# A change to a kernel

A Trainium2 kernel in raw Bass. Each change is traced through the code before it is run; then its result is given, and at the end why.

## The kernel

This version passes the check below. Parts that the changes do not touch are left out, as marked.

~~~python
import concourse.bass as bass
from concourse import mybir
from contextlib import ExitStack
P = 128
GROUP = 16
HIDDEN = 32
KERNELS = 4
CHUNKS = 7
RING = 2 * CHUNKS
BANKS = 7
X_SCALE = 256.0
W_TOP = 2.0 ** 15
GN_EPS = 1e-5
BN_EPS = 1e-5
def columns(ct):
# ... lines 16 to 18 left out
    at, where = 0, {}
    for name, n in sizes:
        where[name] = (at, at + n)
        at += n
    return where, at
class Turn:
    def __init__(self, engine, i):
        self.engine, self.i, self.known = engine, i, {}
    def at(self, per_turn, c):
        if isinstance(self.i, int):
            return self.i * per_turn + c
        if per_turn not in self.known:
            self.known[per_turn] = self.engine.snap(self.i * per_turn)
        return self.known[per_turn] + c
def build(nc, x, wt, par, out):
    f32, f16 = mybir.dt.float32, mybir.dt.float16
    ALU, ACT, AX = mybir.AluOpType, mybir.ActivationFunctionType, mybir.AxisListType
    B, C, HW = x.shape
    CT = C // P
    COLS = HW // CHUNKS
    TURNS = B // 2
    HEADS = 2 * CT + KERNELS
    where, n_par = columns(CT)
    x_d = x.rearrange("b (t p) n -> b p t n", p=P)
    out_d = out.rearrange("b (t p) n -> b p t n", p=P)
    ctx = ExitStack()
    with ctx:
        def sb(name, shape, dt=f32):
            return ctx.enter_context(nc.sbuf_tensor(name, shape, dt))
        def sem(name):
            return ctx.enter_context(nc.semaphore(name))
        xs = sb("x_ring", [P, RING, CT, COLS])
        xn = sb("x_norm", [P, 2, CT, COLS])
        xhi = sb("x_hi", [P, 2, CT, COLS], f16)
        xlo = sb("x_lo", [P, 2, CT, COLS], f16)
        y = sb("y", [P, 2, CT, COLS])
        w = sb("weight", [P, KERNELS, CT, C])
        mix = sb("mixed_weight", [P, CT, C])
        whi = sb("w_hi", [P, 2, CT, C], f16)
        wlo = sb("w_lo", [P, 2, CT, C], f16)
        pa = sb("params", [P, n_par])
        ones = sb("ones", [P, P])
        bst = sb("chunk_stats", [P, 2, CT, CHUNKS, 6])
# ... lines 62 to 74 left out
        tmp = sb("newton", [P, CT])
        rstd = sb("rstd", [P, CT])
        nscale = sb("norm_scale", [P, 2, CT])
        nbias = sb("norm_bias", [P, 2, CT])
        pooled = sb("pooled", [P, CT])
        fcp = sb("fc_pooled", [P, CT, HIDDEN])
        fcs = sb("fc_sums", [P, HIDDEN])
        hid = sb("hidden", [P, HIDDEN])
        prod = sb("head_products", [P, HEADS, HIDDEN])
        z = sb("logits", [P, HEADS])
        kmax = sb("kernel_max", [P, 1])
        ez = sb("exp_logits", [P, HEADS])
        sig = sb("sigmoids", [P, 2 * CT])
        ksum = sb("kernel_sum", [P, 1])
        katt = sb("kernel_att", [P, KERNELS])
        catt = sb("channel_att_scaled", [P, CT])
        oscale = sb("out_scale", [P, 2, CT])
        V36 = CT + HIDDEN
        v_all = sb("bn_vars", [P, V36])
        ln_all = sb("bn_ln", [P, V36])
        r_all = sb("bn_guess", [P, V36])
        t_all = sb("bn_newton", [P, V36])
        rs_all = sb("bn_rstd", [P, V36])
# ... lines 98 to 104 stand in the diff
        wscale = sb("weight_scale", [P, 1])
        unscale = sb("weight_unscale", [P, 1])
        acc = [ctx.enter_context(nc.psum_tensor(f"product_{k}", [P, 512], f32)) for k in range(BANKS)]
# ... lines 108 to 118 stand in the diff
        stats_done = sem("stats_done")
        wsum_ready = sem("wsum_ready")
        catt_ready = sem("catt_ready")
        first_w_ready = sem("first_w_ready")
        wtop_ready = sem("wtop_ready")
        const_ready = sem("const_ready")
        means_ready = sem("means_ready")
        mv_clear = sem("mv_clear")
        var_ready = sem("var_ready")
        norm_ready = sem("norm_ready")
        pooled_ready = sem("pooled_ready")
        logits_ready = sem("logits_ready")
        att_ready = sem("att_ready")
        mix_ready = sem("mix_ready")
        first_mix_ready = sem("first_mix_ready")
        wlo_ready = sem("wlo_ready")
        lo_ready = sem("lo_ready")
        add_done = sem("add_done")
        ln_ready = sem("ln_ready")
        guess_ready = sem("guess_ready")
        exp_ready = sem("exp_ready")
        mix0_ready = sem("mix0_ready")
        whi_ready = sem("whi_ready")
        abs_done = sem("abs_done")
        first_whi_ready = sem("first_whi_ready")
# ... lines 144 to 187 stand in the diff
                if t == CT - 1:
                    ins.then_inc(xn_ready, 1)
# ... lines 190 to 200 stand in the diff
            def guess(turn, b):
                act.wait_ge(var_ready, turn.at(2, b + 1))
                nc.scalar.activation(ln[:, :], ve[:, :], ACT.Ln).then_inc(ln_ready, 1)
                act.wait_ge(ln_ready, turn.at(2, b + 2))
                nc.scalar.activation(r0[:, :], ln[:, :], ACT.Exp, scale=-0.5).then_inc(guess_ready, 1)
            def exponentials(turn, b):
                act.wait_ge(logits_ready, turn.at(2, b + 1))
                nc.scalar.activation(ez[:, :], z[:, :], ACT.Exp, scale=-1.0).then_inc(exp_ready, 1)
            def first_mix(turn, b):
                act.wait_ge(att_ready, turn.at(2, b + 1))
                if b or not isinstance(turn.i, int):
                    act.wait_ge(wlo_ready, turn.at(2, b))
                nc.scalar.activation(mix[:, :, :], w[:, 0], ACT.Copy, scale=katt[:, 0:1]).then_inc(mix0_ready, 1)
            def split_weight(turn, b):
                act.wait_ge(mix_ready, turn.at(2, b))
# ... lines 216 to 271 stand in the diff
        def _(dve):
            done = [0]
            def step(ins):
                done[0] += 1
                ins.then_inc(order, 1)
            def after(turn):
                dve.wait_ge(order, turn.at(2 * STEPS, done[0]))
            STEPS = 31 + CT
            def stats(turn, f, t):
                if t == 0:
                    dve.wait_ge(chunk_in[f % RING], turn.at(16, 16 * (f // RING + 1)))
                ins = nc.vector.bn_stats(bst[:, f // CHUNKS % 2, t, f % CHUNKS], xs[:, f % RING, t])
                if t == CT - 1:
                    ins.then_inc(stats_done, 1)
            def split(turn, f):
                dve.wait_ge(hi_ready, turn.at(RING, f + 1))
                nc.vector.tensor_tensor(xlo[:, f % 2], xn[:, f % 2], xhi[:, f % 2], ALU.subtract).then_inc(lo_ready, 1)
            def add(turn, s, half):
                dve.wait_ge(evac_done, turn.at(4 * RING, BANKS + 4 * s + 2 * half + 2))
                two = slice(2 * half, 2 * half + 2)
                nc.vector.tensor_tensor(xs[:, s, two], xs[:, s, two], y[:, s % 2, two], ALU.add).then_inc(add_done, 1)
            def newton(turn, r, guess_, v, t):
                step(nc.vector.tensor_tensor(t, guess_, guess_, ALU.mult))
                after(turn)
                step(nc.vector.tensor_tensor(t, t, v, ALU.mult))
                after(turn)
                step(nc.vector.tensor_scalar(t, t, -0.5, 1.5, ALU.mult, ALU.add))
                after(turn)
                step(nc.vector.tensor_tensor(r, guess_, t, ALU.mult))
                after(turn)
            def stats_complete(turn, b):
                dve.wait_ge(stats_done, turn.at(RING, CHUNKS * (b + 1)))
            def channel_means(turn, b):
                for t in range(CT):
                    ins = nc.vector.bn_aggr(mv[:, t], bst[:, b % 2, t].rearrange("p c k -> p (c k)"))
                ins.then_inc(means_ready, 1)
            def halves(tile):
                return tile.rearrange("p (g c) -> p g c", c=GROUP)
            def group_mean(turn, b):
                dve.wait_ge(means_ready, turn.at(2, b + 1))
                step(nc.vector.transpose(turned[:, :], mv[:, :, :].rearrange("p t k -> p (t k)")))
                after(turn)
                step(nc.vector.reduce_sum(group_sum[:, 0], halves(turned[:, :]), AX.X))
                after(turn)
                step(nc.vector.tensor_scalar(back[:, 0], group_sum[:, 0].unsqueeze(2).to_broadcast([P, SQ // GROUP, GROUP]),
                                             1.0 / GROUP, None, ALU.mult))
                after(turn)
            def group_var(turn, b):
                step(nc.vector.tensor_tensor(away[:, :], turned[:, :], back[:, 0].rearrange("p g c -> p (g c)"), ALU.subtract))
                after(turn)
                step(nc.vector.tensor_tensor(spread[:, :], away[:, :], away[:, :], ALU.mult))
# ... lines 323 to 331 left out
                nc.vector.scalar_tensor_tensor(out=ve[:, :], in0=grouped[:, 0, 0:CT, 1], scalar=GN_EPS,
                                               in1=grouped[:, 1, 0:CT, 0], op0=ALU.add,
                                               op1=ALU.add).then_inc(var_ready, 1)
                step(nc.vector.tensor_tensor(dev[:, :], mv[:, 0:CT, 0], grouped[:, 0, 0:CT, 0], ALU.subtract))
                step(nc.vector.tensor_copy(gm[:, :], grouped[:, 0, 0:CT, 0]))
            def norms(turn, b):
                u = b % 2
                dve.wait_ge(guess_ready, turn.at(2, b + 2))
# ... lines 340 to 343 left out
                nc.vector.scalar_tensor_tensor(out=nbias[:, u], in0=gm[:, :], scalar=-1.0, in1=nscale[:, u],
                                               op0=ALU.mult, op1=ALU.mult).then_inc(norm_ready, 1)
# ... lines 346 to 348 left out
                nc.vector.tensor_reduce(fcs[:, :], fcp[:, :, :].rearrange("p t a -> p a t"), AX.X,
                                        ALU.add).then_inc(pooled_ready, 1)
            def logits(turn, b):
                dve.wait_ge(hid_done, turn.at(2, b + 1))
# ... lines 353 to 355 left out
                after(turn)
                step(nc.vector.tensor_tensor(hid[:, :], hid[:, :], p_("abn_b"), ALU.add))
                after(turn)
                step(nc.vector.scalar_tensor_tensor(out=prod[:, :, :],
                                                    in0=hid[:, :].unsqueeze(1).to_broadcast([P, HEADS, HIDDEN]),
                                                    scalar=0.0, in1=p_("heads").rearrange("p (j a) -> p j a", a=HIDDEN),
                                                    op0=ALU.max, op1=ALU.mult))
                after(turn)
                step(nc.vector.tensor_reduce(z[:, :], prod[:, :, :], AX.X, ALU.add))
                after(turn)
                step(nc.vector.tensor_tensor(z[:, :], z[:, :], p_("head_bias"), ALU.add))
                after(turn)
                step(nc.vector.reduce_max(kmax[:, :], z[:, 2 * CT:HEADS], AX.X))
                after(turn)
                nc.vector.tensor_scalar(z[:, 2 * CT:HEADS], z[:, 2 * CT:HEADS], kmax[:, 0:1], -1.0,
                                        ALU.subtract, ALU.mult).then_inc(logits_ready, 1)
            def attentions(turn, b):
                dve.wait_ge(exp_ready, turn.at(2, b + 1))
                step(nc.vector.tensor_scalar(sig[:, :], ez[:, 0:2 * CT], 1.0, None, ALU.add))
                step(nc.vector.reduce_sum(ksum[:, :], ez[:, 2 * CT:HEADS], AX.X))
                after(turn)
                step(nc.vector.reciprocal(sig[:, :], sig[:, :]))
                step(nc.vector.reciprocal(ksum[:, :], ksum[:, :]))
                after(turn)
                nc.vector.tensor_scalar(katt[:, :], ez[:, 2 * CT:HEADS], ksum[:, 0:1], None,
                                        ALU.mult).then_inc(att_ready, 1)
            def scaled_attentions(turn, b):
                after(turn)
                step(nc.vector.tensor_tensor(oscale[:, b % 2], sig[:, CT:2 * CT], inv[:, :], ALU.mult))
                return nc.vector.tensor_scalar(catt[:, :], sig[:, 0:CT], wscale[:, 0:1], None, ALU.mult)
            def mix_kernel(turn, b, k):
                if k == 1:
                    dve.wait_ge(att_ready, turn.at(2, b + 1))
                    dve.wait_ge(mix0_ready, turn.at(2, b + 1))
                else:
                    after(turn)
                ins = nc.vector.scalar_tensor_tensor(out=mix[:, :, :], in0=w[:, k], scalar=katt[:, k:k + 1],
                                                     in1=mix[:, :, :], op0=ALU.mult, op1=ALU.add)
                if k == KERNELS - 1:
                    ins.then_inc(mix_ready, 1)
                else:
                    step(ins)
            def split_weight(turn, b, t):
                if t == 0:
                    dve.wait_ge(mix_ready, turn.at(2, b))
                dve.wait_ge(whi_ready, turn.at(2 * CT, CT * b + t + 1))
                ins = nc.vector.scalar_tensor_tensor(out=wlo[:, b % 2, t], in0=mix[:, t], scalar=catt[:, t:t + 1],
                                                     in1=whi[:, b % 2, t], op0=ALU.mult, op1=ALU.subtract)
                if t == CT - 1:
                    ins.then_inc(wlo_ready, 1)
# ... lines 406 to 425 stand in the diff
            stats_complete(start, 0)
# ... lines 427 to 483 stand in the diff
            step(nc.vector.reciprocal(wscale[:, :], wall[:, :]))
            step(nc.vector.tensor_scalar(unscale[:, :], wall[:, :], 1.0 / (W_TOP * X_SCALE), None, ALU.mult))
            after(start)
# ... lines 487 to 499 stand in the diff
                near, far = CHUNKS * (u + 1), CHUNKS * (u + 2)
# ... lines 501 to 549 stand in the diff
                pe.wait_ge(pooled_ready, turn.at(2, b + 1))
                nc.tensor.matmul(hid_p, ones[:, :], fcs[:, :], start=True, stop=True).then_inc(hid_done, 1)
            start = Turn(pe, 0)
            pe.wait_ge(params_in, 16)
            pe.wait_ge(const_ready, 1)
            hidden(start, 0)
            pe.wait_ge(wsum_ready, 1)
            nc.tensor.matmul(top_row, wsum1[:, 0:1], p_("ident"), start=True, stop=True).then_inc(top_moved, 1)
            pe.wait_ge(wtop_ready, 1)
            nc.tensor.matmul(top_all, ones[0:1, :], wtop[0:1, 0:1], start=True, stop=True).then_inc(top_moved, 1)
            def product(turn, s, o):
                k = 4 * s + o
                u = s // CHUNKS
                if o == 0:
# ... lines 564 to 571 stand in the diff
                for t in range(CT):
                    hi, lo = xhi[:, s % 2, t], xlo[:, s % 2, t]
                    nc.tensor.matmul(bank, whi[:, u, t, cols], hi, start=(t == 0), stop=False)
# ... lines 575 to 590 stand in the diff
           L0_conv_fl_w, L0_conv_fl_b, L0_conv_kn_w, L0_conv_kn_b, L0_conv_weight, L0_conv_bn_g, L0_conv_bn_b,
           L0_conv_bn_m, L0_conv_bn_v):
    import numpy as np
    import concourse.bacc as bacc
    from concourse.bass_utils import run_bass_kernel_spmd
    x = np.asarray(x)
    B, C, H, W = x.shape
    CT = C // P
    where, n_par = columns(CT)
    f = np.float32
    par = np.zeros((P, n_par), f)
    def put(name, a):
        a = np.asarray(a)
        lo, hi = where[name]
        par[:, lo:hi] = a.reshape(-1, hi - lo)
    def by_channel(a):
        a = np.asarray(a)
        return np.swapaxes(a.reshape(CT, P, *a.shape[1:]), 0, 1)
# ... lines 609 to 620 left out
    wt = np.ascontiguousarray(np.asarray(L0_conv_weight).reshape(KERNELS, C, CT, P).transpose(3, 0, 2, 1))
    nc = bacc.Bacc("TRN2", target_bir_lowering=False, num_devices=1)
    arrays = {"x": np.ascontiguousarray(x.reshape(B, C, H * W)), "wt": wt, "par": par}
    args = [nc.dram_tensor(n, a.shape, mybir.dt.from_np(a.dtype), kind="ExternalInput").ap() for n, a in arrays.items()]
    out = nc.dram_tensor("out", (B, C, H * W), mybir.dt.float32, kind="ExternalOutput").ap()
    build(nc, *args, out)
    r = run_bass_kernel_spmd(nc, [arrays], core_ids=[0])
    return r.results[0]["out"].reshape(B, C, H, W)
~~~

## The check

Each version is built for the chip and then run in the instruction-level simulator with its race detector on. The run must end, and the outputs must be finite and agree with the reference within bounds. A version can fail by a data race, a semaphore race, a deadlock, NaN or inf, wrong values, a read of memory that it has not written, or a refusal by the build. The simulator fills memory that was never written with NaN and refuses most reads of bytes that still belong to an earlier tile.

## Change 1, to the kernel above

~~~diff
--- before.py
+++ after.py
@@ -98,7 +98,7 @@
         inv = sb("bn_scale", [P, CT])
         arow = sb("abn_scale", [P, HIDDEN])
         obias = sb("out_bias", [P, CT])
-        wsum = sb("weight_abs_sums", [P, KERNELS])
+        wsum = sb("weight_abs_sums", [P, 2 * KERNELS])
         wsum1 = sb("weight_abs_sum", [P, 1])
         wtop = sb("weight_top", [1, 1])
         wall = sb("weight_top_all", [P, 1])
@@ -108,11 +108,15 @@
         small = ctx.enter_context(nc.psum_tensor("small", [P, 512], f32))
         hid_p = small[:, 256:256 + HIDDEN]
         top_row, top_all = small[0:1, 64:64 + P], small[:, 200:201]
-        y_free = y[:, :, :, :].rearrange("p a t n -> p (a t n)")[:, 0:CT * C]
+        HALF_W = CT // 2 * C
+        y_free = y[:, :, :, :].rearrange("p a t n -> p (a t n)")
+        xhi0 = whi[:, 1].rearrange("p t c -> p (t c)")[:, 0:CT * COLS].rearrange("p (t n) -> p t n", t=CT)
+        xlo0 = wlo[:, 1].rearrange("p t c -> p (t c)")[:, 0:CT * COLS].rearrange("p (t n) -> p t n", t=CT)
+        xn0 = y[:, 1]
         def p_(name):
             return pa[:, where[name][0]:where[name][1]]
         params_in = sem("params_in")
-        weight_in = [sem(f"weight_in_{k}") for k in range(KERNELS)]
+        weight_in = [sem(f"weight_in_{j}") for j in range(2 * KERNELS)]
         chunk_in = [sem(f"chunk_in_{k}") for k in range(RING)]
         chunk_out = [sem(f"chunk_out_{k}") for k in range(RING)]
         order = sem("vector_order")
@@ -144,44 +148,68 @@
         xn_ready = sem("xn_ready")
         hi_ready = sem("hi_ready")
         evac_done = sem("evac_done")
+        bn_order = sem("bn_order")
+        bn_vars_ready = sem("bn_vars_ready")
+        bn_guess_ready = sem("bn_guess_ready")
+        bn_ready = sem("bn_ready")
+        xn0_ready = sem("xn0_ready")
+        first_hi_ready = sem("first_hi_ready")
+        first_mix0_ready = sem("first_mix0_ready")
+        half_in = [sem(f"half_in_{h}") for h in range(2)]
+        tail_biased = sem("tail_biased")
+        tail_done = [sem(f"tail_done_{t}") for t in range(CT)]
+        tail_out = [sem(f"tail_out_{t}") for t in range(CT)]
         mm_done = sem("mm_done")
         top_moved = sem("top_moved")
         hid_done = sem("hid_done")
         block = ctx.enter_context(nc.Block())
         NORM_AHEAD, SPLIT_AHEAD = 2, 1
+        EARLY_ADDS = 6
         @block.sync
         def _(sp):
             def load(b, slot):
                 n = slot % CHUNKS
                 sp.dma_start(xs[:, slot], x_d[b, :, :, n * COLS:(n + 1) * COLS]).then_inc(chunk_in[slot], 16)
-            sp.dma_start(pa[:, :], par).then_inc(params_in, 16)
             for slot in range(RING):
-                if slot == CHUNKS + 2:
-                    for k in range(KERNELS):
-                        sp.dma_start(w[:, k], wt[:, k]).then_inc(weight_in[k], 16)
+                if slot == CHUNKS:
+                    sp.dma_start(pa[:, :], par).then_inc(params_in, 16)
+                    for j in range(2 * KERNELS):
+                        k, half = divmod(j, 2)
+                        two = slice(half * CT // 2, (half + 1) * CT // 2)
+                        sp.dma_start(w[:, k, two], wt[:, k, two]).then_inc(weight_in[j], 16)
                 load(slot // CHUNKS, slot)
-            def body(i, last):
+            def body(i, last, first=False):
                 turn = Turn(sp, i)
-                for s in range(RING):
+                for s in range(RING - 1 if last else RING):
                     n = s % CHUNKS
                     b = 2 * i + s // CHUNKS
-                    sp.wait_ge(add_done, turn.at(2 * RING, 4 + 2 * (s + 1)))
+                    if first and s < EARLY_ADDS:
+                        for h in range(2):
+                            sp.wait_ge(half_in[h], 16 * (s + 1))
+                    else:
+                        sp.wait_ge(add_done, turn.at(2 * RING, 4 + 2 * (s + 1)))
                     sp.dma_start(out_d[b, :, :, n * COLS:(n + 1) * COLS], xs[:, s]).then_inc(chunk_out[s], 16)
                     if not last:
                         sp.wait_ge(chunk_out[s], turn.at(16, 16))
                         load(b + 2, s)
-            with sp.Fori(0, TURNS - 1) as i:
+            body(0, False, True)
+            with sp.Fori(1, TURNS - 1) as i:
                 body(i, False)
             body(TURNS - 1, True)
+            for t in range(CT):
+                sp.wait_ge(tail_done[t], 1)
+                sp.dma_start(out_d[B - 1, :, t, (CHUNKS - 1) * COLS:], xs[:, RING - 1, t]).then_inc(tail_out[t], 16)
             for s in range(RING):
-                sp.wait_ge(chunk_out[s], 16 * TURNS)
+                sp.wait_ge(chunk_out[s], 16 * (TURNS if s < RING - 1 else TURNS - 1))
+            for t in range(CT):
+                sp.wait_ge(tail_out[t], 16)
         @block.scalar
         def _(act):
-            def norm(turn, f, t):
+            def norm(turn, f, t, fresh=False):
                 u = f // CHUNKS % 2
                 if t == 0:
                     act.wait_ge(norm_ready, turn.at(2, f // CHUNKS + 1))
-                    if f >= 2 or not isinstance(turn.i, int):
+                    if not fresh:
                         act.wait_ge(lo_ready, turn.at(RING, f - 1))
                 ins = nc.scalar.activation(xn[:, f % 2, t], xs[:, f % RING, t], ACT.Identity,
                                            bias=nbias[:, u, t:t + 1], scale=nscale[:, u, t:t + 1])
@@ -190,11 +218,14 @@
             def split(turn, f):
                 act.wait_ge(xn_ready, turn.at(RING, f + 1))
                 nc.scalar.activation(xhi[:, f % 2], xn[:, f % 2], ACT.Copy).then_inc(hi_ready, 1)
-            def evacuate(turn, s, t):
+            def evacuate(turn, s, t, first):
                 k = 4 * s + t
                 u = s // CHUNKS
                 act.wait_ge(mm_done, turn.at(4 * RING, k + 1))
-                if t % 2 == 0:
+                if first and s < 2 + EARLY_ADDS:
+                    if s >= 2 and t % 2 == 0:
+                        act.wait_ge(half_in[t // 2], 16 * (s - 1))
+                elif t % 2 == 0:
                     act.wait_ge(add_done, turn.at(2 * RING, 2 * s + t // 2 + 1))
                 nc.scalar.activation(y[:, s % 2, t], acc[k % BANKS][:, 0:COLS], ACT.Identity,
                                      bias=obias[:, t:t + 1], scale=oscale[:, u, t:t + 1]).then_inc(evac_done, 1)
@@ -216,56 +247,104 @@
                 for t in range(CT):
                     nc.scalar.activation(whi[:, b % 2, t], mix[:, t], ACT.Copy,
                                          scale=catt[:, t:t + 1]).then_inc(whi_ready, 1)
+            def top(j):
+                k, half = divmod(j, 2)
+                two = slice(half * CT // 2, (half + 1) * CT // 2)
+                act.wait_ge(weight_in[j], 16)
+                if j > 2:
+                    act.wait_ge(abs_done, j - 2)
+                room = y_free[:, j % 3 * HALF_W:(j % 3 + 1) * HALF_W].rearrange("p (t n) -> p t n", n=C)
+                nc.scalar.activation(room, w[:, k, two], ACT.Abs, accum_out=wsum[:, j:j + 1]).then_inc(abs_done, 1)
+            def first_hi(s, t):
+                if s == 0 and t == 0:
+                    act.wait_ge(norm_ready, 1)
+                nc.scalar.activation(xhi0[:, t] if s == 0 else xhi[:, 1, t], xs[:, s, t], ACT.Identity,
+                                     bias=nbias[:, 0, t:t + 1], scale=nscale[:, 0, t:t + 1]).then_inc(first_hi_ready, 1)
+            def mix_first(o):
+                cols = slice(o * P, (o + 1) * P)
+                if o == 1:
+                    act.wait_ge(att_ready, 1)
+                nc.scalar.activation(mix[:, :, cols], w[:, 0, :, cols], ACT.Copy,
+                                     scale=katt[:, 0:1]).then_inc(first_mix0_ready, 1)
+            def weight_hi(o):
+                cols = slice(o * P, (o + 1) * P)
+                if o == 0:
+                    act.wait_ge(catt_ready, 1)
+                act.wait_ge(first_mix_ready, o + 1)
+                for t in range(CT):
+                    nc.scalar.activation(whi[:, 0, t, cols], mix[:, t, cols], ACT.Copy,
+                                         scale=catt[:, t:t + 1]).then_inc(first_whi_ready, 1)
             act.preload_act_table_set("natural_log_exp_and_others")
             act.sem_inc(evac_done, BANKS)
+            act.sem_inc(ln_ready, 1)
+            act.sem_inc(guess_ready, 1)
+            act.sem_inc(whi_ready, CT)
+            act.sem_inc(mix0_ready, 1)
+            act.sem_inc(xn_ready, 1)
+            act.sem_inc(hi_ready, 2)
             start = Turn(act, 0)
-            act.wait_ge(const_ready, 2)
-            nc.scalar.activation(ln_all[:, :], v_all[:, :], ACT.Ln).then_inc(ln_ready, 1)
-            act.wait_ge(ln_ready, 1)
-            nc.scalar.activation(r_all[:, :], ln_all[:, :], ACT.Exp, scale=-0.5).then_inc(guess_ready, 1)
+            act.wait_ge(bn_vars_ready, 1)
+            nc.scalar.activation(ln_all[:, :], v_all[:, :], ACT.Ln).then_inc(bn_guess_ready, 1)
+            act.wait_ge(bn_guess_ready, 1)
+            nc.scalar.activation(r_all[:, :], ln_all[:, :], ACT.Exp, scale=-0.5).then_inc(bn_guess_ready, 1)
+            top(0)
+            top(1)
             guess(start, 0)
+            for j in range(2, 6):
+                top(j)
+            first_hi(0, 0)
+            exponentials(start, 0)
+            top(6)
+            top(7)
+            for t in range(1, CT):
+                first_hi(0, t)
+            mix_first(1)
+            weight_hi(0)
+            mix_first(2)
+            first_hi(1, 0)
+            first_hi(1, 1)
+            weight_hi(1)
+            first_hi(1, 2)
+            first_hi(1, 3)
+            mix_first(3)
+            weight_hi(2)
+            norm(start, 1, 0, True)
+            norm(start, 1, 1, True)
+            weight_hi(3)
+            norm(start, 1, 2, True)
+            norm(start, 1, 3, True)
             for t in range(CT):
-                norm(start, 0, t)
-            split(start, 0)
-            for k in range(KERNELS):
-                act.wait_ge(weight_in[k], 16)
-                if k:
-                    act.wait_ge(abs_done, k)
-                nc.scalar.activation(y_free, w[:, k], ACT.Abs, accum_out=wsum[:, k:k + 1]).then_inc(abs_done, 1)
-                if k == 0:
-                    exponentials(start, 0)
-                if k == 1:
-                    first_mix(start, 0)
-            for t in range(CT):
-                norm(start, 1, t)
-            act.wait_ge(catt_ready, 1)
-            for o in range(CT):
-                cols = slice(o * P, (o + 1) * P)
-                act.wait_ge(first_mix_ready, o + 1)
-                for t in range(CT):
-                    ins = nc.scalar.activation(whi[:, 0, t, cols], mix[:, t, cols], ACT.Copy, scale=catt[:, t:t + 1])
-                    ins.then_inc(whi_ready if o == 0 else first_whi_ready, 1)
-            def body(i, last):
+                norm(start, 2, t, True)
+            split(start, 2)
+            def body(i, last, first=False):
                 turn = Turn(act, i)
+                early = {"guess": (3, 3), "exp": (4, 2), "mix": (4, 2), "split": (5, 3)}
+                usual = {"guess": (3, 0), "exp": (4, 0), "mix": (4, 1), "split": (5, 2)}
                 for s in range(RING):
                     n, b = s % CHUNKS, s // CHUNKS + 1
                     prepare = not (last and b == 2)
+                    at = early if first and b == 1 else usual
                     for t in range(CT):
-                        if t == 0 and not (last and s + SPLIT_AHEAD >= RING):
+                        if t == 0 and not (first and s < 2) and not (last and s + SPLIT_AHEAD >= RING):
                             split(turn, s + SPLIT_AHEAD)
-                        evacuate(turn, s, t)
-                        if not (last and s + NORM_AHEAD >= RING):
+                        if not (last and s == RING - 1):
+                            evacuate(turn, s, t, first)
+                        if last and s == RING - 2:
+                            nc.scalar.activation(xs[:, s + 1, t], xs[:, s + 1, t], ACT.Identity,
+                                                 bias=obias[:, t:t + 1]).then_inc(tail_biased, 1)
+                        if not (first and s == 0) and not (last and s + NORM_AHEAD >= RING):
                             norm(turn, s + NORM_AHEAD, t)
                         if prepare:
-                            if (n, t) == (3, 0):
+                            if (n, t) == at["guess"]:
                                 guess(turn, b)
-                            if (n, t) == (4, 0):
+                            if (n, t) == at["exp"]:
                                 exponentials(turn, b)
-                            if (n, t) == (4, 1):
+                            if (n, t) == at["mix"]:
                                 first_mix(turn, b)
-                            if (n, t) == (5, 2):
+                            if (n, t) == at["split"]:
                                 split_weight(turn, b)
-            with act.Fori(0, TURNS - 1) as i:
+            body(0, False, True)
+            with act.Fori(1, TURNS - 1) as i:
                 body(i, False)
             body(TURNS - 1, True)
         @block.vector
@@ -406,20 +485,9 @@
                 else:
                     step(ins)
             start = Turn(dve, 0)
-            dve.sem_inc(add_done, 4)
+            dve.sem_inc(add_done, 4 + 2 * EARLY_ADDS)
             nc.vector.memset(mv[:, :, :], 0.0).then_inc(mv_clear, 1)
             nc.vector.memset(ones[:, :], 1.0).then_inc(const_ready, 1)
-            dve.wait_ge(params_in, 16)
-            nc.vector.tensor_scalar(v_all[:, :], pa[:, where["bn_v"][0]:where["abn_v"][1]], BN_EPS, None,
-                                    ALU.add).then_inc(const_ready, 1)
-            dve.wait_ge(guess_ready, 1)
-            newton(start, rs_all[:, :], r_all[:, :], v_all[:, :], t_all[:, :])
-            step(nc.vector.tensor_tensor(inv[:, :], p_("bn_g"), rs_all[:, 0:CT], ALU.mult))
-            step(nc.vector.tensor_tensor(arow[:, :], p_("abn_g"), rs_all[:, CT:V36], ALU.mult))
-            after(start)
-            step(nc.vector.tensor_tensor(obias[:, :], p_("bn_m"), inv[:, :], ALU.mult))
-            after(start)
-            step(nc.vector.tensor_tensor(obias[:, :], p_("bn_b"), obias[:, :], ALU.subtract))
             for f in range(CHUNKS):
                 for t in range(CT):
                     stats(start, f, t)
@@ -427,57 +495,49 @@
             dve.wait_ge(mv_clear, 1)
             channel_means(start, 0)
             group_mean(start, 0)
-            for t in range(CT):
-                stats(start, CHUNKS, t)
             group_var(start, 0)
-            stats(start, CHUNKS + 1, 0)
             norms(start, 0)
-            stats(start, CHUNKS + 1, 1)
-            stats(start, CHUNKS + 1, 2)
+            dve.wait_ge(bn_ready, 1)
             logits(start, 0)
-            stats(start, CHUNKS + 1, 3)
             attentions(start, 0)
-            split(start, 0)
-            def first_mix(o):
+            def add_kernel(o, k):
                 cols = slice(o * P, (o + 1) * P)
+                if k == 1 and o:
+                    dve.wait_ge(first_mix0_ready, o)
+                else:
+                    after(start)
                 if o == 0:
-                    dve.wait_ge(att_ready, 1)
-                    dve.wait_ge(mix0_ready, 1)
-                for k in range(1, KERNELS):
-                    if k > 1:
-                        after(start)
-                    if o == 0:
-                        dve.wait_ge(weight_in[k], 16)
-                    ins = nc.vector.scalar_tensor_tensor(out=mix[:, :, cols], in0=w[:, k, :, cols],
-                                                         scalar=katt[:, k:k + 1], in1=mix[:, :, cols],
-                                                         op0=ALU.mult, op1=ALU.add)
-                    if k == KERNELS - 1:
-                        ins.then_inc(first_mix_ready, 1)
-                    else:
-                        step(ins)
+                    for half in range(2):
+                        dve.wait_ge(weight_in[2 * k + half], 16)
+                ins = nc.vector.scalar_tensor_tensor(out=mix[:, :, cols], in0=w[:, k, :, cols],
+                                                     scalar=katt[:, k:k + 1], in1=mix[:, :, cols],
+                                                     op0=ALU.mult, op1=ALU.add)
+                if k == KERNELS - 1:
+                    ins.then_inc(first_mix_ready, 1)
+                else:
+                    step(ins)
             def first_split(o):
                 cols = slice(o * P, (o + 1) * P)
                 dve.wait_ge(first_mix_ready, o + 1)
                 for t in range(CT):
-                    if o == 0:
-                        dve.wait_ge(whi_ready, t + 1)
-                    else:
-                        dve.wait_ge(first_whi_ready, CT * (o - 1) + t + 1)
-                    ins = nc.vector.scalar_tensor_tensor(out=wlo[:, 0, t, cols], in0=mix[:, t, cols],
-                                                         scalar=catt[:, t:t + 1], in1=whi[:, 0, t, cols],
-                                                         op0=ALU.mult, op1=ALU.subtract)
-                    if t == CT - 1:
-                        ins.then_inc(first_w_ready, 1)
-                    elif (o, t) == (0, 0):
-                        ins.then_inc(wlo_ready, 1)
-                    else:
-                        step(ins)
-            first_mix(0)
-            first_mix(1)
-            dve.wait_ge(abs_done, KERNELS)
+                    dve.wait_ge(first_whi_ready, CT * o + t + 1)
+                    nc.vector.scalar_tensor_tensor(out=wlo[:, 0, t, cols], in0=mix[:, t, cols],
+                                                   scalar=catt[:, t:t + 1], in1=whi[:, 0, t, cols],
+                                                   op0=ALU.mult, op1=ALU.subtract).then_inc(first_w_ready, 1)
+            def first_norm(t):
+                nc.vector.tensor_scalar(xn0[:, t], xs[:, 0, t], nscale[:, 0, t:t + 1], nbias[:, 0, t:t + 1],
+                                        ALU.mult, ALU.add).then_inc(xn0_ready, 1)
+            dve.wait_ge(att_ready, 1)
+            for half in range(2):
+                dve.wait_ge(weight_in[half], 16)
+            step(nc.vector.tensor_scalar(mix[:, :, 0:P], w[:, 0, :, 0:P], katt[:, 0:1], None, ALU.mult))
+            add_kernel(0, 1)
+            dve.wait_ge(abs_done, 2 * KERNELS)
             nc.vector.reduce_sum(wsum1[:, :], wsum[:, :], AX.X).then_inc(wsum_ready, 1)
+            add_kernel(0, 2)
             dve.wait_ge(top_moved, 1)
             nc.vector.reduce_max(wtop[:, :], top_row, AX.X).then_inc(wtop_ready, 1)
+            add_kernel(0, 3)
             dve.wait_ge(top_moved, 2)
             step(nc.vector.tensor_scalar(wall[:, :], top_all, 1e-30, None, ALU.max))
             after(start)
@@ -487,13 +547,32 @@
             step(nc.vector.tensor_scalar(wscale[:, :], wscale[:, :], W_TOP, None, ALU.mult))
             step(nc.vector.tensor_scalar(inv[:, :], inv[:, :], unscale[:, 0:1], None, ALU.mult))
             scaled_attentions(start, 0).then_inc(catt_ready, 1)
+            add_kernel(1, 1)
             dve.wait_ge(catt_ready, 1)
-            for o in range(CT):
-                if o > 1:
-                    first_mix(o)
-                first_split(o)
-            for t in range(CT):
-                stats(start, CHUNKS + 2, t)
+            first_split(0)
+            add_kernel(1, 2)
+            add_kernel(1, 3)
+            add_kernel(2, 1)
+            first_split(1)
+            add_kernel(2, 2)
+            add_kernel(2, 3)
+            add_kernel(3, 1)
+            first_split(2)
+            add_kernel(3, 2)
+            add_kernel(3, 3)
+            first_norm(0)
+            first_norm(1)
+            first_split(3)
+            first_norm(2)
+            first_norm(3)
+            dve.wait_ge(xn0_ready, CT)
+            dve.wait_ge(first_hi_ready, CT)
+            nc.vector.tensor_tensor(xlo0, xn0, xhi0, ALU.subtract).then_inc(lo_ready, 1)
+            dve.wait_ge(first_hi_ready, 2 * CT)
+            dve.wait_ge(xn_ready, 2)
+            nc.vector.tensor_tensor(xlo[:, 1], xn[:, 1], xhi[:, 1], ALU.subtract).then_inc(lo_ready, 1)
+            dve.sem_inc(wlo_ready, 1)
+            split(start, 2)
             before = done[0]
             def stats_at(s, t):
                 u, n = divmod(s, CHUNKS)
@@ -501,49 +580,103 @@
                 whole = {(0, 0): near + 3, (0, 2): near + 4, (1, 0): near + 5, (1, 3): near + 6,
                          (2, 2): far, (4, 0): far + 1, (6, 2): far + 2}
                 return [(whole[n, t], tile) for tile in range(CT)] if (n, t) in whole else []
-            def body(i, last):
+            def first_stats_at(s, t):
+                whole = {(0, 0): 7, (0, 1): 8, (0, 2): 9, (0, 3): 10, (2, 2): 11, (2, 3): 12, (3, 0): 13,
+                         (6, 1): 14, (6, 2): 15, (6, 3): 16}
+                return [(whole[s, t], tile) for tile in range(CT)] if (s, t) in whole else []
+            def body(i, last, first=False):
                 turn = Turn(dve, i)
                 done[0] = before
+                early = {"means": (3, 1), "mean": (3, 1), "var": (3, 1), "norms": (4, 0), "logits": (4, 2),
+                         "att": (4, 3), "mix": [(5, 0), (5, 1), (5, 2)], "split": {(6, 0): (0, 1, 2, 3)}}
+                usual = {"means": (2, 0), "mean": (2, 1), "var": (3, 0), "norms": (3, 1), "logits": (3, 3),
+                         "att": (4, 1), "mix": [(4, 2), (5, 0), (5, 1)], "split": {(5, 3): (0, 1), (6, 0): (2, 3)}}
                 for s in range(RING):
                     n, b = s % CHUNKS, s // CHUNKS + 1
                     prepare = not (last and b == 2)
+                    at = early if first and b == 1 else usual
                     for t in range(CT):
-                        if t == 0 and s:
-                            if prepare and n == 2:
-                                stats_complete(turn, b)
+                        if t == 0 and prepare and n == at["means"][0]:
+                            stats_complete(turn, b)
+                        if t == 0 and s and not (first and s - 1 < EARLY_ADDS):
                             add(turn, s - 1, 1)
-                        for f, tile in stats_at(s, t):
+                        for f, tile in (first_stats_at if first and s < CHUNKS else stats_at)(s, t):
                             if not (last and f >= RING):
                                 stats(turn, f, tile)
-                        if prepare and (n, t) == (3, 1):
+                        if prepare and (n, t) == at["norms"]:
                             norms(turn, b)
-                        if prepare and (n, t) == (4, 1):
+                        if prepare and (n, t) == at["att"]:
                             attentions(turn, b)
                             step(scaled_attentions(turn, b))
-                        if t == 1 and not (last and s + SPLIT_AHEAD >= RING):
+                        if t == 1 and not (first and s < 2) and not (last and s + SPLIT_AHEAD >= RING):
                             split(turn, s + SPLIT_AHEAD)
-                        if t == 2:
+                        if t == 2 and not (first and s < EARLY_ADDS) and not (last and s == RING - 1):
                             add(turn, s, 0)
                         if prepare:
-                            if (n, t) == (2, 0):
+                            if (n, t) == at["means"]:
                                 channel_means(turn, b)
-                            if (n, t) == (2, 1):
+                            if (n, t) == at["mean"]:
                                 group_mean(turn, b)
-                            if (n, t) == (3, 0):
+                            if (n, t) == at["var"]:
                                 group_var(turn, b)
-                            if (n, t) == (3, 3):
+                            if (n, t) == at["logits"]:
                                 logits(turn, b)
-                            if (n, t) in ((4, 2), (5, 0), (5, 1)):
-                                mix_kernel(turn, b, {(4, 2): 1, (5, 0): 2, (5, 1): 3}[n, t])
-                            if (n, t) in ((5, 3), (6, 0)):
-                                for j in {3: (0, 1), 0: (2, 3)}[t]:
+                            if (n, t) in at["mix"]:
+                                mix_kernel(turn, b, 1 + at["mix"].index((n, t)))
+                            if (n, t) in at["split"]:
+                                for j in at["split"][n, t]:
                                     split_weight(turn, b, j)
                     if s == CHUNKS - 1:
                         assert done[0] - before == STEPS, done[0] - before
-                add(turn, RING - 1, 1)
-            with dve.Fori(0, TURNS - 1) as i:
+                if not last:
+                    add(turn, RING - 1, 1)
+                    return
+                for t in range(CT):
+                    k = CT * (RING - 1) + t
+                    dve.wait_ge(tail_biased, t + 1)
+                    dve.wait_ge(mm_done, turn.at(4 * RING, k + 1))
+                    nc.vector.scalar_tensor_tensor(out=xs[:, RING - 1, t], in0=acc[k % BANKS][:, 0:COLS],
+                                                   scalar=oscale[:, 1, t:t + 1], in1=xs[:, RING - 1, t],
+                                                   op0=ALU.mult, op1=ALU.add).then_inc(tail_done[t], 1)
+            body(0, False, True)
+            with dve.Fori(1, TURNS - 1) as i:
                 body(i, False)
             body(TURNS - 1, True)
+        @block.gpsimd
+        def _(pool):
+            done = [0]
+            def step(ins):
+                done[0] += 1
+                ins.then_inc(bn_order, 1)
+            def after():
+                pool.wait_ge(bn_order, done[0])
+            pool.wait_ge(params_in, 16)
+            nc.gpsimd.tensor_scalar(v_all[:, :], pa[:, where["bn_v"][0]:where["abn_v"][1]], BN_EPS, None,
+                                    ALU.add).then_inc(bn_vars_ready, 1)
+            pool.wait_ge(bn_guess_ready, 2)
+            step(nc.gpsimd.tensor_tensor(t_all[:, :], r_all[:, :], r_all[:, :], ALU.mult))
+            after()
+            step(nc.gpsimd.tensor_tensor(t_all[:, :], t_all[:, :], v_all[:, :], ALU.mult))
+            after()
+            step(nc.gpsimd.tensor_scalar(t_all[:, :], t_all[:, :], -0.5, 1.5, ALU.mult, ALU.add))
+            after()
+            step(nc.gpsimd.tensor_tensor(rs_all[:, :], r_all[:, :], t_all[:, :], ALU.mult))
+            after()
+            step(nc.gpsimd.tensor_tensor(inv[:, :], p_("bn_g"), rs_all[:, 0:CT], ALU.mult))
+            step(nc.gpsimd.tensor_tensor(arow[:, :], p_("abn_g"), rs_all[:, CT:V36], ALU.mult))
+            after()
+            step(nc.gpsimd.tensor_tensor(obias[:, :], p_("bn_m"), inv[:, :], ALU.mult))
+            after()
+            nc.gpsimd.tensor_tensor(obias[:, :], p_("bn_b"), obias[:, :], ALU.subtract).then_inc(bn_ready, 1)
+            def add(s, half):
+                pool.wait_ge(evac_done, BANKS + 4 * s + 2 * half + 2)
+                if s:
+                    pool.wait_ge(half_in[half], 16 * s)
+                two = slice(2 * half, 2 * half + 2)
+                pool.dma_start(xs[:, s, two], y[:, s % 2, two], accum_op=ALU.add).then_inc(half_in[half], 16)
+            for s in range(EARLY_ADDS):
+                for half in range(2):
+                    add(s, half)
         @block.tensor
         def _(pe):
             def hidden(turn, b):
@@ -564,8 +697,6 @@
                     if s % CHUNKS == 0:
                         pe.wait_ge(wlo_ready, turn.at(2, u + 1))
                     pe.wait_ge(lo_ready, turn.at(RING, s + 1))
-                if s == 0:
-                    pe.wait_ge(first_w_ready, o + 1)
                 pe.wait_ge(evac_done, turn.at(4 * RING, k + 1))
                 bank = acc[k % BANKS][:, 0:COLS]
                 cols = slice(o * P, (o + 1) * P)
@@ -575,16 +706,43 @@
                     nc.tensor.matmul(bank, whi[:, u, t, cols], lo, start=False, stop=False)
                     ins = nc.tensor.matmul(bank, wlo[:, u, t, cols], hi, start=False, stop=(t == CT - 1))
                 ins.then_inc(mm_done, 1)
-            def body(i, last):
+            def first_part(s, o, low):
+                k = CT * s + o
+                hi, lo = (xhi0, xlo0) if s == 0 else (xhi[:, 1], xlo[:, 1])
+                bank = acc[k % BANKS][:, 0:COLS]
+                cols = slice(o * P, (o + 1) * P)
+                if low:
+                    pe.wait_ge(lo_ready, s + 1)
+                    for t in range(CT):
+                        ins = nc.tensor.matmul(bank, whi[:, 0, t, cols], lo[:, t], start=False, stop=(t == CT - 1))
+                    ins.then_inc(mm_done, 1)
+                    return
+                pe.wait_ge(evac_done, k + 1)
+                for t in range(CT):
+                    pe.wait_ge(first_hi_ready, CT * s + t + 1)
+                    pe.wait_ge(first_w_ready, CT * o + t + 1)
+                    nc.tensor.matmul(bank, whi[:, 0, t, cols], hi[:, t], start=(t == 0), stop=False)
+                    nc.tensor.matmul(bank, wlo[:, 0, t, cols], hi[:, t], start=False, stop=False)
+            def first_products():
+                for s, o in ((0, 0), (0, 1), (1, 0), (1, 1), (0, 2), (1, 2), (0, 3)):
+                    first_part(s, o, False)
+                for s, o in ((0, 0), (0, 1), (0, 2), (0, 3), (1, 0), (1, 1), (1, 2)):
+                    first_part(s, o, True)
+                first_part(1, 3, False)
+                first_part(1, 3, True)
+            def body(i, last, first=False):
                 turn = Turn(pe, i)
-                for s in range(RING):
+                if first:
+                    first_products()
+                for s in range(2 if first else 0, RING):
                     n, b = s % CHUNKS, s // CHUNKS + 1
                     prepare = not (last and b == 2)
                     for o in range(CT):
                         product(turn, s, o)
-                        if prepare and (n, o) == (3, 2):
+                        if prepare and (n, o) == ((4, 1) if first and b == 1 else (3, 2)):
                             hidden(turn, b)
-            with pe.Fori(0, TURNS - 1) as i:
+            body(0, False, True)
+            with pe.Fori(1, TURNS - 1) as i:
                 body(i, False)
             body(TURNS - 1, True)
 def kernel(x, L0_conv_fc_w, L0_conv_abn_g, L0_conv_abn_b, L0_conv_abn_m, L0_conv_abn_v, L0_conv_ch_w, L0_conv_ch_b,
~~~

### Trace

1. The hunks in order.
 - `wsum` grows to 2·KERNELS columns.
 - `y_free` covers all of `y`. `xhi0`, `xlo0`, `xn0` alias `whi[:,1]`, `wlo[:,1]`, `y[:,1]`. `weight_in` becomes eight semaphores.
 - New semaphores for the batch-norm chain, the first products, `half_in` and the tail. `EARLY_ADDS = 6`.
 - Sync: params and half weights load after chunk 6; turn 0 is peeled; a four-part tail store is added.
 - Scalar: `fresh`, `first`, `top`, `first_hi`, `mix_first`, `weight_hi`; initial `sem_inc`s; `early`/`usual` placements; a tail bias.
 - Vector: the `params_in` wait and batch-norm steps go; start-up stats for chunks 7 to 9 go; `add_kernel`, `first_norm`, `first_stats_at`, `early`, tail combine come in.
 - GpSimd: the batch-norm chain and twelve accumulating DMAs.
 - Tensor: `first_part`, `first_products`, a peeled turn.

2. Aliases. CT is 4 (`4 * s + o`), so C = 512 and `HALF_W` = 1024; three rooms need 3072 of 8·COLS elements. HW is not printed, but COLS cannot exceed 512 and must be at least 384; 56×56 would give 448, where `y` holds 3584 and 4·448 = 1792 fits the 2048 of `whi[:,1]`. `xn0` overlaps rooms 1 and 2, yet `first_norm` follows `dve.wait_ge(abs_done, 2 * KERNELS)`. Room reuse: `top(3)` waits `abs_done` 1, which is `top(0)`. `whi[:,1]` is rewritten by `split_weight` at (5,3), after evacuations whose `mm_done` values cover products of chunk 0. These close.

3. Does the removed `params_in` wait leave Vector reading unloaded `pa`? `norms(start, 0)` waits `guess_ready` 2. One count is the `sem_inc`; the other is `guess(start, 0)`, queued on Scalar behind `act.wait_ge(bn_vars_ready, 1)`, which GpSimd raises after `pool.wait_ge(params_in, 16)`. The chain orders it. `arow` and `inv` sit behind `dve.wait_ge(bn_ready, 1)`. GpSimd operands are all SBUF, and each dependent step waits on `bn_order`, which the Trainium skill's GPSIMD page asks for between dependent Pool instructions that cross cores.

4. Start-up handshakes. Scalar reaches `weight_hi(0)` once `catt_ready` is 1 and `first_mix_ready` 1. Vector's `first_split(0)` takes `first_whi_ready` 1 to 4. `add_kernel(1, 3)` raises `first_mix_ready` to 2 for `weight_hi(1)`; `mix_first(2)` precedes that and serves `add_kernel(2, 1)`. `mix_first(3)` follows `weight_hi(1)` and serves `add_kernel(3, 1)`, which comes before `first_split(2)`; `weight_hi(2)` needs only `first_mix_ready` 3 from `add_kernel(2, 3)`. `weight_hi(3)` then needs `add_kernel(3, 3)`, reached once `weight_hi(2)` is done. No cycle here.

5. First products. The first seven high parts have k = 0, 1, 4, 5, 2, 6, 3: seven distinct banks. Low parts raise `mm_done` in order k = 0 to 6, then k = 7 in bank 0 waits `evac_done` 8 = 7 + evacuation of k = 0. `lo_ready` reaches 1 and 2 from the two direct subtractions, 3 from `split(start, 2)`. `xn_ready` 1 + norms of chunks 1 and 2 gives 3, and `hi_ready` 2 + 1 gives 3. These match the body, which skips those pieces.

6. Accumulating DMAs. `add(s, half)` waits `evac_done` 7 + 4s + 2·half + 2 and its own `half_in` at 16·s, so one DMA per semaphore is in flight, as the Trainium skill's DMA page requires. Scalar's reuse of `y` at s = 2 waits `half_in` 16. At s = 8 it waits `add_done` 17 = 16 initial + `add(6, 0)`. Sync at s = 6 waits 18. Counts agree.

7. Placement of statistics in peeled turn 0. Start-up now runs only `for f in range(CHUNKS)`, so `stats_done` stands at 7 on entering the body: one increment per chunk, at `t == CT - 1`. `first_stats_at` gives chunk 7 at (0,0), 8 at (0,1), 9 at (0,2), 10 at (0,3), 11 at (2,2), 12 at (2,3), 13 at (3,0).
 The early table says `"means": (3, 1)`. The body tests `if t == 0 and prepare and n == at["means"][0]: stats_complete(turn, b)`, so this fires at s = 3, t = 0 with b = 1.
 The wait is `dve.wait_ge(stats_done, turn.at(RING, CHUNKS * (b + 1)))`, which is 14.

8. What has raised `stats_done` by then? Chunks 0 to 6 give 7 and chunks 7 to 12 give 6: a total of 13. The fourteenth comes from `stats(turn, 13, 3)`. Within the same trip, `for f, tile in (first_stats_at if first and s < CHUNKS else stats_at)(s, t)` stands below the `stats_complete` line, so chunk 13's instructions follow the wait on Vector's own queue.
 Could another engine supply the count? Only `stats` increments `stats_done`, on Vector; no printed `sem_inc` names it. Vector cannot pass a wait whose increment lies behind it in its own stream.

9. Is the order harmless in the usual table? There `"means": (2, 0)` and `near + 6` is at (1,3), one chunk earlier, so the count is complete when the wait is reached. The old code had the same ordering with n == 2. Only the early schedule puts the last statistics in the very trip that begins with the wait.

10. Consequence. Vector stops at s = 3, t = 0 of turn 0. `split(turn, 4)` never runs, so `lo_ready` stays at 4 (chunks 0 to 3), Tensor stops at product(4), and Scalar and Sync stop behind it.

11. Tail, briefly. At s = 12 Scalar biases `xs[:, 13, t]` after waiting `xn_ready` in `split(13)`. Vector combines after `tail_biased` and `mm_done`, reading one PSUM operand. `chunk_out[13]` is expected at 16·(TURNS−1), matching the skipped store. It closes.

12. Ranking. The copies, aliases, DMA adds and bank order examined hold up. The self-blocked wait for `stats_done` 14 with 13 available is met on every schedule, in turn 0, before any later region matters. The forecast is a hang on the Vector queue.

Verdict before the run: it deadlocks (chance of passing: 3 in 100).

### Result

The version deadlocked.

~~~text
DeadlockException: Deadlock detected!
simulate(): machine quiescent with 8 timeline(s) still parked — deadlock:
  Core 0: DVE waits for an instruction of its own.
  The program has branches, so an instruction said to be still to come may never run.
  Core 0: DVE is stuck at I-1745 (EventSemaphore, just before kernel.py:362): stats_done (Sem138) is 13 and must be >= 14. DVE I-1749 (BNStats, kernel.py:362) would add 1, but comes 4 instructions after this wait, on the same engine; 28 more instructions would add to it.
  Core 0: PE is stuck at I-3116 (EventSemaphore, just before kernel.py:705): lo_ready (Sem154) is 4 and must be >= 5. DVE I-1751 (TensorTensor, kernel.py:367) would add 1, but comes 5 instructions after I-1745, where DVE is stuck; 37 more instructions would add to it.
  Core 0: ACT is stuck at I-552 (Activation, kernel.py:234): var_ready (Sem146) is 1 and must be >= 2. DVE I-1773 (TensorScalarPtr, kernel.py:411) would add 1, but comes 18 instructions after I-1745, where DVE is stuck; 4 more instructions would add to it.
  Core 0: SP is stuck at I-96 (EventSemaphore, just before kernel.py:191): half_in_0 (Sem173) is 64 and must be >= 80. PL I-2813 (DMACopy, kernel.py:676) would add 16, but comes 1 instruction after I-2812, where PL is stuck; 1 more instruction would add to it.
  Core 0: PL is stuck at I-2812 (EventSemaphore, just before kernel.py:676): evac_done (Sem165) is 23 and must be >= 25. ACT I-559 (Activation, kernel.py:230) would add 1, but comes 4 instructions
~~~

## Trying a fix

Steps 7 and 8 found this: DVE is stuck at I-1745 with `stats_done` 13 of 14, and I-1749, four instructions later, is chunk 13's increment. The repair tests the whole `at["means"]` pair, so the early wait moves to (3, 1) and the usual one stays at (2, 0).

~~~diff
--- before.py
+++ after.py
@@ -597,5 +597,5 @@
                     at = early if first and b == 1 else usual
                     for t in range(CT):
-                        if t == 0 and prepare and n == at["means"][0]:
+                        if prepare and (n, t) == at["means"]:
                             stats_complete(turn, b)
                         if t == 0 and s and not (first and s - 1 < EARLY_ADDS):
~~~

At (3, 1) chunk 13's statistics from (3, 0) stand ahead of the wait, so 14 is reached and `channel_means` still follows it. No increment, step count or tile changes, and the usual placement is identical. Vector then reaches `split(turn, 4)`, on which PE waits. The guess, logits, mix and split handshakes of the early table recount without a cycle. The remaining risk is a race in the peeled turn or the tail, which the hang kept from running. Chance of passing: 82 in 100.

The patched version passed the check.

The run confirms that testing the pair (3, 1) lets the wait be met, and that no second fault shows in the simulator; the patched version was not run on a chip. The patch cures the fault: `stats_complete` still waits for the full count, and `channel_means` still follows it. It gives up no part of the change. Placing chunk 13's statistics at (2, 3) beside chunk 12's is another possible repair, untested.

## Why change 1 failed

A wait cannot be met by an increment that stands behind it in the same engine's stream. The code's order and the message give this rule. The Trainium skill's tensor engine page gives VectorE a strict FIFO, and its hang page lists unsatisfiable waits as a cause, so a chip would hang too (not run). Before the change, the wait stood at n == 2 and chunk 13's statistics at (1, 3), one trip earlier.

The trace in hindsight. The forecast of the trace was right, and steps 7 and 8 decided it. Step 10 is right that `lo_ready` stays at 4: two direct subtractions, `split(start, 2)` and the split of chunk 3. Its words "Tensor stops at product(4), and Scalar and Sync stop behind it" are false for Scalar and for Sync. All 16 evacuations of chunks 0 to 3 ran (`evac_done` 7 + 16 = 23), and Scalar then stopped in `guess`, at `var_ready` 1 of 2, which Vector itself must raise. Sync waits for `half_in_0` 80 from GpSimd, which waits for Scalar's `evac_done` 25, so its chain also leads to Vector and not to Tensor. The patched version's pass supports the closures of steps 2 to 6 and 11 in the simulator.

To carry over. When a schedule decides where an engine's waits and increments stand, as the table of this peeled first trip does, put each wait after every increment of the same engine that it needs to reach its count, and check the order of statements inside one trip as well.
